# A change to a kernel

A Trainium2 kernel in Tile for eight cores. Each change is traced through the code before it is run; then its result is given, and at the end why.

## The inputs

From the reference program:

~~~python
kernel_name = 'mk_conv_preact_d2_conv_nchw384_f32d79'
~~~

The reference program's inputs, by name, type and shape, before any split over the cores:

~~~text
x: bfloat16 [16, 384, 32, 32]
L0_conv_qkv_w: bfloat16 [1152, 384]
L0_conv_proj_w: bfloat16 [384, 384]
L0_conv_proj_b: bfloat16 [384]
L1_conv_weight_coord: bfloat16 [1, 4, 2]
L1_conv_radius: bfloat16 [1, 4, 1, 1]
L1_conv_weights: bfloat16 [1, 384, 4]
~~~

## The kernel

This version passes the check below. Parts that the changes do not touch are left out, as marked.

~~~python
import concourse.bass as bass
from concourse.bass import OrderedEngineSet
import concourse.tile as tile
from concourse import mybir
from concourse.libnrt import PhysicalAddress, logical_to_physical_core_id, get_dma_mask_from_physical
BF = mybir.dt.bfloat16
F32 = mybir.dt.float32
I32 = mybir.dt.int32
AF = mybir.ActivationFunctionType
OP = mybir.AluOpType
AX = mybir.AxisListType
ET = mybir.EngineType
SCALE = 32 ** -0.5
EPS = 1e-5
def input_shard_spec():
    return {"x": (("core_a", "core_b", "hbm"), None, None, None)}
def free_range(ap):
    step = ap.ap[0][0]
    lo = ap.offset % step
    return lo, lo + sum((n - 1) * st for st, n in ap.ap[1:]) + 1
class Engine:
    def __init__(self, clock, eng, kind):
        self.clock, self.eng, self.kind = clock, eng, kind
    def __getattr__(self, op):
        real = getattr(self.eng, op)
        if op.startswith("dma") or op not in Clock.OPS:
            return real
        def call(*a, **k):
            r = real(*a, **k)
            if self.clock.on:
                self.clock.account(self.kind, op, a, k)
            return r
        return call
class Clock:
    OPS = {"matmul", "transpose", "tensor_copy", "tensor_scalar", "tensor_tensor", "scalar_tensor_tensor", "activation", "copy",
           "bn_stats", "bn_aggr", "tensor_mul", "tensor_add", "tensor_sub", "reciprocal", "reduce_sum", "memset", "affine_select", "iota"}
    def __init__(self, nc):
        self.nc, self.on = nc, True
        self.t = dict(pe=0.0, dve=0.0, pool=0.0, act=0.0)
        self.written, self.read, self.need = {}, {}, {}
        self.slots = {"misc": [None] * 2, "s": [None] * 3}
        self.mark = 0.0
        self.tensor, self.vector = Engine(self, nc.tensor, "pe"), Engine(self, nc.vector, "dve")
        self.gpsimd, self.scalar = Engine(self, nc.gpsimd, "pool"), Engine(self, nc.scalar, "act")
    def __getattr__(self, name):
        return getattr(self.nc, name)
    def release(self, tile):
        return 0.0 if tile is None else self.read.get(tile, 1e12)
    def soonest(self, pool):
        return min(self.release(x) for x in self.slots[pool])
    def take(self, pool, ap):
        held = self.slots[pool]
        m = min(range(len(held)), key=lambda n: self.release(held[n]))
        r = self.release(held[m])
        self.need[ap.name] = r if r < 1e12 else 0.0
        held[m] = ap.name
# ... lines 57 to 98 left out
def kernel(tc, ins, outs):
# ... lines 100 to 106 left out
    with ExitStack() as es:
        cp = es.enter_context(tc.tile_pool(name="const", bufs=1))
        wp = es.enter_context(tc.tile_pool(name="work", bufs=2))
        pp = es.enter_context(tc.tile_pool(name="pt", bufs=17))
        sps = es.enter_context(tc.psum_pool(name="sps", bufs=3))
        mps = es.enter_context(tc.psum_pool(name="mps", bufs=2))
        es.enter_context(tc.manual_schedule(engines={ET.PE, ET.Activation, ET.DVE}))
        every = nc.dram_tensor("every_dram", [8, 3, 128, 1024], BF).ap()
        outsb = [None, None]
        nc.scalar.preload_act_table_set("natural_log_exp_and_others")
        xs = [cp.tile([128, 3, 1024], BF, name=f"x{i}", tag=f"x{i}") for i in range(2)]
        wq_nat = cp.tile([128, 9, 384], BF, name="wq_nat", tag="wq_nat")
        pj_nat = cp.tile([128, 3, 384], BF, name="pj_nat")
        xv = [x[i].rearrange("(cb c) h w -> c cb (h w)", c=128) for i in range(2)]
        wqv = qkv_w.rearrange("(ob o) c -> o ob c", o=128)
        for cb in (0, 2, 1):
            nc.sync.dma_start(out=xs[0][:, cb, :], in_=xv[0][:, cb, :])
        for ob in (0, 3, 1, 4, 2, 5):
# ... lines 125 to 127 left out
        pb = cp.tile([128, 3], BF, name="pb")
        wcb = cp.tile([128, 8], BF, name="wcb")
        rdb = cp.tile([128, 4], BF, name="rdb")
        wnat = cp.tile([128, 384, 4], BF, name="wnat")
        wT4 = cp.tile([128, 384], BF, name="wT4")
        warm = cp.tile([128, 512], BF, name="warm", tag="esum")
        nc.vector.memset(warm[:], 0.0)
        ident = cp.tile([128, 128], BF, name="ident")
# ... lines 136 to 138 left out
        gav = cp.tile([128, 3, 384], BF, name="gav")
# ... lines 140 to 150 left out
        vt = [cp.tile([128, 8, 12, 33], BF, name=f"v{i}", tag=f"v{i}") for i in range(2)]
# ... lines 152 to 158 left out
        pbf = cp.tile([128, 3], F32, name="pbf")
        rr = cp.tile([128, 4], F32, name="rr")
        nc.sync.dma_start(out=wcb[:], in_=wco.rearrange("a b c -> (a b c)").partition_broadcast(128))
        nc.sync.dma_start(out=rdb[:], in_=rad.rearrange("a b c d -> (a b c d)").partition_broadcast(128))
        sel = cp.tile([128, 4, 128], BF, name="sel")
# ... lines 164 to 166 left out
        wrow = cp.tile([128, 4, 384], BF, name="wrow")
        nc.gpsimd.tensor_copy(wrow[:], wnat[:].rearrange("q c p -> q p c"))
        wT = cp.tile([128, 3, 1152], BF, name="wT", tag="wT")
        pT = cp.tile([128, 3, 384], BF, name="pT")
        def warm_pe(n, alloc=None, src=None):
            ps = (alloc or misc)([128, 512])
            src = warm[:] if src is None else src
            for _ in range(n):
                nc.tensor.matmul(ps[:], lhsT=src[:, 0:128], rhs=src, start=True, stop=True)
            clock.read[ps[:].name] = clock.t["pe"]
        def misc(shape, dt=F32):
            t = mps.tile(shape, dt, name="misc", tag="misc")
            clock.take("misc", t[:])
            return t
        def big(shape, dt=F32):
            t = sps.tile(shape, dt, name="s", tag="s")
            clock.take("s", t[:])
            return t
        def wtrans(dst, nat, ob, alloc=misc, eng=None):
            ps = alloc([128, 3, 128], BF)
            for cb in range(3):
                nc.tensor.transpose(ps[:, cb, :], nat[:, ob, cb * 128:(cb + 1) * 128], ident[:])
            yield 200
            if eng is nc.scalar:
                nc.scalar.copy(dst[:, :, ob * 128:(ob + 1) * 128], ps[:])
            else:
                nc.vector.tensor_copy(dst[:, :, ob * 128:(ob + 1) * 128], ps[:])
        def stat_tile(nblk):
            return wp.tile([128, 3, nblk, 6], F32, name="bnst", tag=f"bnst{nblk}")
        pres = {}
        def gn_pre(st, mv, hl, cbs=(0, 1, 2), on=nc):
            for cb in cbs:
                on.vector.bn_aggr(out=mv[:, cb, 0:2], in_=st[:, cb, :, :])
            on.vector.tensor_mul(mv[:, :, 2:3], mv[:, :, 0:1], mv[:, :, 0:1])
            on.vector.tensor_scalar(out=hl[:, 0], in0=mv[:], scalar1=1.0 / 12.0, scalar2=None, op0=OP.mult)
            on.vector.scalar_tensor_tensor(out=hl[:, 1], in0=mv[:], scalar=1.0 / 12.0, in1=hl[:, 0], op0=OP.mult, op1=OP.subtract)
        def gn_finish(st, name, alloc=misc, cbs=(0, 1, 2), mv=None, raw=False):
            if mv is None:
                mv = wp.tile([128, 3, 3], F32, name="bnmv")
            hl = wp.tile([128, 2, 3, 3], BF, name="bnhl")
            gn_pre(st, mv, hl, cbs)
            pres[name] = (mv, hl)
            yield ("d", 2)
            ps = alloc([128, 3, 2])
            blocks = [(0, 0), (1, 0), (0, 1), (1, 1), (2, 1), (1, 2), (2, 2)]
            seq = [(k, ob, e) for e in range(2) for k, ob in blocks]
            for m, (k, ob, e) in enumerate(seq):
                lhsT = gav[:, k, ob * 128:(ob + 1) * 128]
                nc.tensor.matmul(ps[:, ob, :], lhsT=lhsT, rhs=hl[:, e, k, 0:2], start=(m == 0), stop=False, skip_group_check=True)
                if not (raw and k == 2):
                    nc.tensor.matmul(ps[:, ob, 1:2], lhsT=lhsT, rhs=hl[:, e, k, 2:3], start=False, stop=(m == len(seq) - 1),
                                     skip_group_check=True)
            yield 400
            g = cp.tile([128, 3, 2], F32, name=f"g_{name}")
            nm = cp.tile([128, 3, 1], F32, name=f"nm_{name}")
            var = wp.tile([128, 3, 1], F32, name="bnvar")
            m2 = wp.tile([128, 3, 1], F32, name="bnm2")
            nc.vector.tensor_scalar(out=nm[:], in0=ps[:, :, 0:1], scalar1=-1.0, scalar2=None, op0=OP.mult)
            nc.vector.tensor_mul(m2[:], nm[:], ps[:, :, 0:1])
            nc.vector.tensor_add(var[:], m2[:], ps[:, :, 1:2])
            nc.vector.tensor_scalar(out=var[:], in0=var[:], scalar1=0.0, scalar2=EPS, op0=OP.max, op1=OP.add)
            nms[name] = nm
            yield ("d", 2)
            nc.scalar.activation(out=var[:], in_=var[:], func=AF.Ln)
            nc.scalar.activation(out=g[:, :, 1:2], in_=var[:], func=AF.Exp, scale=-0.5)
            gs[name] = g
        gs, nms = {}, {}
        xn = [None, None]
        qt = [cp.tile([128, 3, 1024], BF, name=f"q{i}", tag=f"q{i}") for i in range(2)]
        kt = [cp.tile([128, 3, 1024], BF, name=f"k{i}", tag=f"k{i}") for i in range(2)]
        stats_b = []
        def gn1_stats(i):
            st = stat_tile(2)
            stats_b.append(st)
            for cb in range(3):
                for h in range(2):
                    nc.vector.bn_stats(out=st[:, cb, h, :], in_=xs[i][:, cb, h * 512:(h + 1) * 512])
                    yield
        def gn1(i, alloc=misc, first=False):
            st = stat_tile(2)
            mv = wp.tile([128, 3, 3], F32, name="bnmv")
# ... lines 248 to 250 left out
            if first:
                junk = wp.tile([128, 1024], BF, name="junk", tag="xn", bufs=1)
# ... lines 253 to 273 left out
            xn[i] = wp.tile([128, 3, 1024], BF, name="xn", tag="xn", bufs=1)
            for h in range(2):
                for cb in range(3):
                    nc.vector.tensor_scalar(out=xn[i][:, cb, h * 512:(h + 1) * 512], in0=xs[i][:, cb, h * 512:(h + 1) * 512],
                                            scalar1=nms[f"a{i}"][:, cb, 0:1], scalar2=g[:, cb, 1:2], op0=OP.add, op1=OP.mult)
        def qk_unit(i, dst, ob, off, h, alloc=misc, eng=None):
            ps = alloc([128, 512])
            for cb in range(3):
                nc.tensor.matmul(ps[:], lhsT=wT[:, cb, off + ob * 128: off + (ob + 1) * 128],
                                 rhs=xn[i][:, cb, h * 512:(h + 1) * 512], start=(cb == 0), stop=(cb == 2))
                yield 263
            if eng is nc.scalar:
                nc.scalar.copy(dst[:, ob, h * 512:(h + 1) * 512], ps[:])
            else:
                nc.vector.tensor_copy(dst[:, ob, h * 512:(h + 1) * 512], ps[:])
        def v_unit(i, mb):
            ps = misc([128, 384])
            for cb in range(3):
                nc.tensor.matmul(ps[:], lhsT=xn[i][:, cb, mb * 128:(mb + 1) * 128], rhs=wT[:, cb, 768:1152],
                                 start=(cb == 0), stop=(cb == 2))
            yield 600
            nc.vector.tensor_copy(vt[i][:, mb, :, 0:32], ps[:].rearrange("m (h d) -> m h d", d=32))
        rec = [cp.tile([128, 4, 3, 2, 4], F32, name=f"rec{i}") for i in range(2)]
        def qk_mm(i, nq, ob, mp):
            s2 = [big([128, 2, 2, 256]) for _ in range(2)]
            for k in range(2):
                mb = 2 * mp + k
                for h in range(4):
                    nc.tensor.matmul(s2[h // 2][:, h % 2, k, :], lhsT=kt[i][32 * h:32 * h + 32, ob, mb * 128:(mb + 1) * 128],
                                     rhs=qt[i][32 * h:32 * h + 32, ob, nq * 256:(nq + 1) * 256], start=True, stop=True)
            return s2
        def av_mm(i, nq, ob, mp, p2, acc):
            for j in range(4):
                for k in range(2):
                    mb = 2 * mp + k
                    for nb in range(2):
                        nc.tensor.matmul(acc[:, nb, j, :], lhsT=p2[j // 2][:, j % 2, k, nb * 128:(nb + 1) * 128],
                                         rhs=vt[i][:, mb, 4 * ob + j, :], start=(mb == 0 and j == 0 and nb == 0),
                                         stop=(mb == 7 and j == 3 and nb == 1), skip_group_check=True)
                if j % 2:
                    progress[(i, nq, ob)] = progress.get((i, nq, ob), 0) + 1
                    yield 200
        def av_group(i, nq, ob, ps):
            acc = misc([128, 2, 4, 33])
            for mp in range(4):
                yield from av_mm(i, nq, ob, mp, ps[mp], acc)
            av_fin(i, nq, ob, acc)
            if ob == 2:
                post_quarter(i, nq)
        atoks, progress = {}, {}
        def av_fin(i, nq, ob, acc):
            if ob == 0:
                atoks[(i, nq)] = wp.tile([128, 2, 384], BF, name="atok", tag="atok")
            atok = atoks[(i, nq)]
            r = rec[i][:, nq, ob]
            nc.vector.reciprocal(out=r, in_=acc[:, :, :, 32])
            nc.vector.tensor_tensor(
                out=atok[:, :, ob * 128:(ob + 1) * 128].rearrange("p a (b d) -> p a b d", d=32),
                in0=acc[:, :, :, 0:32], in1=r.unsqueeze(3).to_broadcast([128, 2, 4, 32]), op=OP.mult)
        aTs, x1ps = {}, {}
        def at_unit(i, nq, alloc=misc):
            atok = atoks[(i, nq)]
            ps = alloc([128, 3, 256], BF)
            for cb in range(3):
                for nb in range(2):
                    nc.tensor.transpose(ps[:, cb, nb * 128:(nb + 1) * 128], atok[:, nb, cb * 128:(cb + 1) * 128], ident[:])
            yield 450
            if True:
                aTs[(i, nq)] = wp.tile([128, 3, 256], BF, name="aT", tag="aT")
            nc.vector.tensor_copy(aTs[(i, nq)][:], ps[:])
        x1 = [cp.tile([128, 3, 1024], BF, name=f"x1_{i}", tag=f"x1_{i}") for i in range(2)]
        st2 = {}
        def proj_unit(i, nq, obs, alloc=misc):
            aT = aTs[(i, nq)]
            if i not in st2:
                st2[i] = wp.tile([128, 3, 4, 6], F32, name="st2", tag="st2")
            if obs[0] == 0:
                x1ps[(i, nq)] = wp.tile([128, 3, 256], BF, name="x1p", tag="x1p")
# ... lines 352 to 359 left out
            for n, ob in enumerate(obs):
                nc.vector.scalar_tensor_tensor(out=x1[i][:, ob, sl], in0=ps[:, n, :], scalar=pbf[:, ob:ob + 1],
                                               in1=xs[i][:, ob, sl], op0=OP.add, op1=OP.add)
                nc.vector.tensor_copy(x1p[:, ob, :].rearrange("c (t r w) -> c t r w", t=2, w=16),
                                      x1[i][:, ob, sl].rearrange("c (r t w) -> c t r w", t=2, w=16))
        def x1_stats(i, nq, obs):
            for ob in obs:
                nc.vector.bn_stats(out=st2[i][:, ob, nq, :], in_=x1[i][:, ob, nq * 256:(nq + 1) * 256])
        pbd = cp.tile([128, 3, 128], BF, name="pbd")
        ones_n = cp.tile([128, 256], BF, name="ones_n")
        nc.gpsimd.memset(ones_n[:], 1.0)
        xp = cp.tile([128, 8, 4, 384], BF, name="xp")
        tz = cp.tile([128, 4, 2, 18, 21], BF, name="tz")
        def build_toeplitz():
# ... lines 374 to 378 left out
            pi = cp.tile([128, 1], I32, name="pi")
            nc.gpsimd.iota(pi[:], pattern=[[0, 1]], base=0, channel_multiplier=1)
            pf = cp.tile([128, 1], F32, name="pf")
            nc.gpsimd.tensor_copy(pf[:], pi[:])
            ki = cp.tile([128, 8], I32, name="ki")
            nc.gpsimd.iota(ki[:], pattern=[[-16, 8]], base=-16, channel_multiplier=1)
            kf = cp.tile([128, 8], F32, name="kf")
# ... lines 386 to 390 left out
            cf = cp.tile([128, 1], F32, name="cf")
            nc.gpsimd.tensor_scalar(out=cf[:], in0=rf, scalar1=-16.0, scalar2=None, op0=OP.mult)
            nc.gpsimd.tensor_add(cf[:], cf[:], pf[:])
            wcf = cp.tile([128, 8], F32, name="wcf")
            nc.gpsimd.tensor_copy(wcf[:], wcb[:])
            dci = cp.tile([128, 2, 21], I32, name="dci")
            nc.gpsimd.iota(dci[:], pattern=[[5, 2], [-1, 21]], base=0, channel_multiplier=0)
            dri = cp.tile([128, 18], I32, name="dri")
            nc.gpsimd.iota(dri[:], pattern=[[-1, 18]], base=5, channel_multiplier=0)
            dc = cp.tile([128, 42], F32, name="dc")
            dr = cp.tile([128, 18], F32, name="dr")
# ... lines 402 to 405 left out
            def side(d, n, woff, sgn, name):
                pen = cp.tile([128, n], F32, name=f"pen{name}")
                nc.gpsimd.tensor_mul(pen[:], d[:], d[:])
                nc.gpsimd.tensor_scalar(out=pen[:], in0=pen[:], scalar1=30.0, scalar2=1e30, op0=OP.is_gt, op1=OP.mult)
                a = cp.tile([128, 4, n], F32, name=f"side{name}")
                b = cp.tile([128, 4, n], F32, name=f"sideb{name}")
# ... lines 412 to 424 left out
            for p in range(4):
                for j in range(2):
                    tf = wp.tile([128, 18, 21], F32, name="tf", tag="tf", bufs=1)
# ... lines 428 to 431 left out
            jci = cp.tile([128, 11], I32, name="jci")
            nc.gpsimd.iota(jci[:], pattern=[[1, 11]], base=-5, channel_multiplier=0)
            jc = cp.tile([128, 11], F32, name="jc")
# ... lines 435 to 438 left out
            for p in range(4):
                nc.gpsimd.tensor_scalar(out=kk[:, p, 0:11], in0=kc[:, p, :], scalar1=kr[:, p, 0:1], scalar2=0.0,
                                        op0=OP.add, op1=OP.max)
        kk = cp.tile([128, 4, 128], BF, name="kk")
        nc.gpsimd.memset(kk[:], 0.0)
        inr = cp.tile([128, 32], BF, name="inr")
        nc.gpsimd.memset(inr[:], 1.0)
        nc.gpsimd.affine_select(out=inr[:], in_=inr[:], compare_op=OP.is_ge, fill=0.0, base=-5, pattern=[[1, 32]], channel_multiplier=1)
        nc.gpsimd.affine_select(out=inr[:], in_=inr[:], compare_op=OP.is_ge, fill=0.0, base=36, pattern=[[-1, 32]], channel_multiplier=-1)
        ecn = cp.tile([128, 3, 1024], BF, name="ecn")
        def ones_conv():
            yield ("d", 6)
            ps = misc([128, 4, 32])
            for p in range(4):
                nc.tensor.matmul(ps[:, p, :], lhsT=kk[:, p, :], rhs=inr[:], start=(p == 0), stop=(p == 3), skip_group_check=True)
            yield 130
            o1 = cp.tile([128, 4, 32], BF, name="o1")
            nc.vector.tensor_copy(o1[:], ps[:])
            prod = cp.tile([128, 4, 32, 32], BF, name="prod", tag="outsb0")
            for p in range(4):
                nc.gpsimd.tensor_tensor(out=prod[:, p], in0=o1[:, p, :].unsqueeze(2).to_broadcast([128, 32, 32]),
                                        in1=inr[:].unsqueeze(1).to_broadcast([128, 32, 32]), op=OP.mult)
            yield ("d", 14)
            esum = cp.tile([128, 1024], BF, name="esum", tag="esum")
            esums.append(esum)
            for h in range(2):
                ps = misc([128, 16, 32])
                for p in range(4):
                    nc.tensor.matmul(ps[:], lhsT=sel[:, p, :], rhs=prod[:, p, h * 16:(h + 1) * 16, :], start=(p == 0), stop=(p == 3))
# ... lines 468 to 470 left out
            for h in range(2):
                for cb in range(3):
                    ps = misc([128, 512])
                    nc.tensor.matmul(ps[:], lhsT=wT4[:, cb * 128:(cb + 1) * 128], rhs=esum[:, h * 512:(h + 1) * 512], start=True, stop=True)
                    yield 263
                    nc.vector.tensor_copy(ecn[:, cb, h * 512:(h + 1) * 512], ps[:])
                    yield ("d", 1)
        def xt_unit(i, tl):
            x1p = x1ps[(i, tl // 2)]
            ps = misc([128, 384], BF)
            for cb in range(3):
                nc.tensor.transpose(ps[:, cb * 128:(cb + 1) * 128], x1p[:, cb, (tl % 2) * 128:(tl % 2 + 1) * 128], ident[:])
            yield 220
            if clock.t["pool"] > clock.t["dve"] + 2500:
                nc.vector.tensor_tensor(out=xp[:, tl], in0=ps[:].unsqueeze(1).to_broadcast([128, 4, 384]), in1=wrow[:], op=OP.mult)
                return
            xr = wp.tile([128, 384], BF, name="xr", tag="xr")
            nc.vector.tensor_copy(xr[:], ps[:])
            nc.gpsimd.tensor_tensor(out=xp[:, tl], in0=xr[:].unsqueeze(1).to_broadcast([128, 4, 384]), in1=wrow[:], op=OP.mult)
        def conv_mms(ps, half, lhs, tis=(0, 1, 2, 3), on=nc, first=True, row0=0):
            o = ps.rearrange("c (r w) -> c r w", w=32)
            seq = []
            for ti in tis:
                lo, hi = max(8 * ti - 5, 16 * half), min(8 * ti + 13, 16 * half + 16)
                if lo < hi:
                    for tj in range(2):
                        for p in range(4):
                            seq.append((ti, tj, p, lo, hi))
            cost = 0
            for n, (ti, tj, p, lo, hi) in enumerate(seq):
                c0 = 11 * tj
                on.tensor.matmul(o[:, lo - 16 * half - row0:hi - 16 * half - row0, c0:c0 + 21], lhsT=lhs(ti * 2 + tj, p),
                                 rhs=tz[:, p, tj, lo - (8 * ti - 5):hi - (8 * ti - 5), :],
                                 start=first, stop=(n == len(seq) - 1), skip_group_check=True)
                first = False
                cost += max(30, (hi - lo) * 21 * 0.513)
                if cost > 300:
                    yield cost
                    cost = 0
            yield cost
        cvs = {}
        def conv_early(i, cb, step2, alloc=misc):
            if cb == 0 and not step2:
                cvs[i] = cp.tile([128, 3, 512], F32, name=f"cv{i}", tag="wq_nat")
            ps = alloc([128, 512])
            yield from conv_mms(ps[:], 0, lambda tl, p: xp[:, tl, p, cb * 128:(cb + 1) * 128], (2,) if step2 else (0, 1))
            if step2:
                nc.vector.tensor_add(cvs[i][:, cb, 352:512], cvs[i][:, cb, 352:512], ps[:, 352:512])
            else:
                nc.vector.tensor_copy(cvs[i][:, cb, :], ps[:])
        def finish_rows(i, cb, half, src, c0=0, c1=512):
            g, nm = gs[f"b{i}"], nms[f"b{i}"]
            sl = slice(half * 512 + c0, half * 512 + c1)
            ut = wp.tile([128, 512], F32, name="u0", tag="u0")
            u = ut[:, 0:c1 - c0]
            nc.vector.scalar_tensor_tensor(out=u, in0=ecn[:, cb, sl], scalar=nm[:, cb, 0:1], in1=src,
                                           op0=OP.mult, op1=OP.add)
            dst = outsb[i][:, cb, sl] if i == 0 else outsb[i][:, half, cb, c0:c1]
            nc.vector.scalar_tensor_tensor(out=dst, in0=u, scalar=g[:, cb, 1:2],
                                           in1=x1[i][:, cb, sl], op0=OP.mult, op1=OP.add)
        def conv_late(i, cb, alloc=misc):
            ps = alloc([128, 512])
            yield from conv_mms(ps[:], 1, lambda tl, p: xp[:, tl, p, cb * 128:(cb + 1) * 128])
            finish_rows(i, cb, 1, ps[:])
        flags = {}
        ones1 = cp.tile([128, 1], BF, name="ones1")
        nc.vector.memset(ones1[:], 1.0)
        def check_rows(i, alloc=misc):
            r = rec[i][:].rearrange("p a b c d -> p (a b c d)")
            t1 = wp.tile([128, 96], F32, name="ck1", bufs=1)
            t2 = wp.tile([128, 96], BF, name="ck2", bufs=1)
            nc.vector.tensor_scalar(out=t1[:], in0=r, scalar1=1e-25, scalar2=None, op0=OP.is_ge)
            nc.vector.scalar_tensor_tensor(out=t2[:], in0=r, scalar=1e25, in1=t1[:], op0=OP.is_le, op1=OP.mult)
            yield ("d", 2)
            ps = alloc([1, 96])
            nc.tensor.matmul(ps[:], lhsT=ones1[:], rhs=t2[:], start=True, stop=True)
            yield 60
            fi = cp.tile([1, 1], I32, name=f"flag{i}")
            with nc.allow_low_precision("a whole number up to 12288"):
                nc.vector.reduce_sum(out=fi[:], in_=ps[:], axis=AX.X)
            yield ("d", 2)
            flags[i] = nc.values_load(fi[0:1, 0:1], engines=[ET.PE, ET.Activation, ET.DVE], min_val=0, max_val=128 * 96)
        class Serial:
            def __init__(self, sem):
                self.sem, self.n, self.last = sem, 0, None
                self.engs = OrderedEngineSet([ET.PE, ET.Activation, ET.DVE])
                self.regs = nc.alloc_registers(sem.name, engines=self.engs)
                nc.regs_mov(self.regs, 0)
                self.rebase(0)
                self.tensor, self.vector, self.scalar = (SerialEngine(self, e) for e in (nc.tensor, nc.vector, nc.scalar))
            def rebase(self, n):
                if n:
                    nc.regs_alu(self.regs, self.regs, n, op=OP.add)
                self.base, self.n, self.last = nc.snap(self.regs, min_val=0, max_val=60000), 0, None
            def wait(self, eng):
                if not (eng is nc.tensor and self.last is eng) and not (eng is self.last and self.n == 0):
                    eng.wait_ge(self.sem, self.base + self.n)
                self.last = eng
            def loop(self, count, body):
                self.rebase(self.n)
                with nc.Fori(0, count, 1, engines=self.engs) as it:
                    self.rebase(0)
                    body(it)
                    self.rebase(self.n)
                self.rebase(0)
        class SerialEngine:
            def __init__(self, order, eng):
                self.order, self.eng = order, eng
            def __getattr__(self, op):
                def call(*a, **k):
                    self.order.wait(self.eng)
                    getattr(self.eng, op)(*a, **k).then_inc(self.order.sem, 1)
                    self.order.n += 1
                return call
        rmx = cp.tile([128, 2], F32, name="rmx")
        rdn = cp.tile([128, 2], F32, name="rdn")
        hmask = cp.tile([128, 4], F32, name="hmask")
# ... lines 588 to 592 left out
        def redo(i):
            bank = misc([128, 512])
            m32 = bank[:]
            m16 = m32.bitcast(BF)
            wflat = wnat[:].rearrange("p a b -> p (a b)")
            pflat = pj_nat[:].rearrange("p a b -> p (a b)")
            at, aT, qm = wflat[:, 0:384], wflat[:, 384:768].rearrange("p (a b) -> p a b", a=3), wflat[:, 768:896]
            pr, pts, x1r = esums[0][:], pflat[:, 0:1024], pflat[:, 0:768].rearrange("p (a b) -> p a b", a=3)
            x1r = (last_x1p[0] if i else x1ps[(0, 3)])
            steps, fin = tc.alloc_semaphore(f"redo_steps{i}"), tc.alloc_semaphore(f"redo_fin{i}")
            ds = bass.ds
            finished = {}
            with tc.If(flags[i] < 128 * 96):
                with tc.tile_critical(name=f"redo{i}", done=finished):
                    clock.on = False
                    se = Serial(steps)
                    def tokens(t):
                        def block(ob):
                            def head(h):
                                hd = ob * 4 + h
                                se.vector.tensor_scalar(out=qm, in0=qt[i][:, ds(ob, 1), ds(t * 128, 128)].rearrange("p a b -> p (a b)"),
                                                        scalar1=hmask[:, ds(h, 1)], scalar2=None, op0=OP.mult)
                                def scores(k):
                                    se.tensor.matmul(m32, lhsT=qm, rhs=kt[i][:, ds(ob, 1), k * 512:(k + 1) * 512].rearrange("p a b -> p (a b)"),
                                                     start=True, stop=True)
                                for k in range(2):
                                    scores(k)
                                    se.vector.reduce_max(out=rmx[:, k:k + 1], in_=m32, axis=AX.X)
                                se.vector.tensor_tensor(out=rmx[:, 0:1], in0=rmx[:, 0:1], in1=rmx[:, 1:2], op=OP.max)
                                se.vector.tensor_scalar(out=rmx[:, 0:1], in0=rmx[:, 0:1], scalar1=-SCALE, scalar2=None, op0=OP.mult)
                                for k in range(2):
                                    scores(k)
# ... lines 625 to 633 left out
                                se.vector.reciprocal(out=rdn[:, 0:1], in_=rdn[:, 0:1])
                                se.vector.tensor_scalar(out=at[:, ds(hd * 32, 32)], in0=m32[:, 0:32], scalar1=rdn[:, 0:1], scalar2=None, op0=OP.mult)
                            se.loop(4, head)
                        se.loop(3, block)
# ... lines 638 to 640 left out
                        def project(ob):
                            for kb in range(3):
                                se.tensor.matmul(m32[:, 0:128], lhsT=pT[:, kb, ds(ob * 128, 128)], rhs=aT[:, kb, :], start=(kb == 0), stop=(kb == 2))
                            se.vector.scalar_tensor_tensor(
                                out=x1[i][:, ds(ob, 1), ds(t * 128, 128)].rearrange("p a b -> p (a b)"), in0=m32[:, 0:128], scalar=pbf[:, ds(ob, 1)],
                                in1=xs[i][:, ds(ob, 1), ds(t * 128, 128)].rearrange("p a b -> p (a b)"), op0=OP.add, op1=OP.add)
                        se.loop(3, project)
                    def quarter_again(q):
                        for cb in range(3):
                            src = x1[i][:, cb, ds(q * 256, 256)]
                            se.vector.bn_stats(out=st2[i][:, cb, ds(q, 1), :].rearrange("p a b -> p (a b)"), in_=src)
                            se.vector.tensor_copy(x1r[:, cb, :].rearrange("c (t r w) -> c t r w", t=2, w=16), src.rearrange("c (r t w) -> c t r w", t=2, w=16))
                        for t in range(2):
                            for cb in range(3):
                                se.tensor.transpose(m16[:, cb * 128:(cb + 1) * 128], x1r[:, cb, t * 128:(t + 1) * 128], ident[:])
                            se.vector.tensor_tensor(out=xp[:, ds(q * 2 + t, 1)].rearrange("p a b c -> p (a b) c"),
                                                    in0=m16[:, 0:384].unsqueeze(1).to_broadcast([128, 4, 384]), in1=wrow[:], op=OP.mult)
                    def rows_again(cb):
                        for step2 in range(2 - i):
                            for _ in conv_mms(m32, 0, lambda tl, p: xp[:, tl, p, ds(cb * 128, 128)], (2,) if step2 else (0, 1), se):
                                pass
                            dst = cvs[i][:, ds(cb, 1), :].rearrange("p a b -> p (a b)")
                            if step2:
                                dst = cvs[i][:, ds(cb, 1), 352:512].rearrange("p a b -> p (a b)")
                                se.vector.tensor_add(dst, dst, m32[:, 352:512])
                            else:
                                se.vector.tensor_copy(dst, m32)
# ... lines 668 to 671 left out
                    nc.vector.nop().then_inc(fin, 1)
                    tiles = [bank, wnat, pj_nat, esums[0], rmx, rdn, hmask, qt[i], kt[i], vt[i], ident, pT, pbf, xs[i], x1[i], st2[i],
                             xp, wrow, tz, cvs[i]]
                    tiles.append(x1r)
                    clock.on = True
                    clock.read[m32.name] = t["pe"]
                    finished[(fin, 1)] = [t[:] for t in tiles]
# ... lines 679 to 682 left out
        def open_exchange(outs_, n):
            return colst.enter_context(tc.collective(replica_groups=groups, shared_outs=outs_, sems=n))
        pieces = []
        def route(arm):
            r = arm.logical % 8
            root = logical_to_physical_core_id(arm.logical - r, arm.node_id_4)
            return r, root
        def arrivals(arm):
            return sum(bin(get_dma_mask_from_physical(logical_to_physical_core_id(arm.logical + q, arm.node_id_4), arm.pa.phys)).count("1")
                       for q in range(1, 8))
        def send(arm, root, dst, src, sem):
            pa = PhysicalAddress.from_phys(root, node_id=arm.node_id_4)
            col[0].remote_dma(dst, src, remote_sem=sem, pid=pa.pnc, routing_id=pa.rid,
                              dma_engine_mask=get_dma_mask_from_physical(arm.pa.phys, root))
        def send_a():
            for arm in tc.SwitchCoreId([ET.Pool, ET.SP], n=128):
                r, root = route(arm)
                if r == 0:
                    col[0].wait_entry_barrier(synchronizes=[every])
                    col[0].wait_inc(col[0].sems[0], arrivals(arm), acquire=[every])
                    for cb in range(3):
                        nc.sync.dma_start(out=outv[0, cb, :, 0, :], in_=outsb[0][:, cb, :])
                        nc.sync.dma_start(out=outr[0, cb, 1:8], in_=every[1:8, cb])
                else:
                    send(arm, root, every[r].rearrange("cb c f -> c cb f"), outsb[0][:], col[0].sems[0])
        def store_b(q, piece):
            h, cb, c0, c1 = piece
            (nc.scalar if q % 2 else nc.sync).dma_start(out=outv[1, cb, :, q, h * 512 + c0:h * 512 + c1], in_=(landing[q] if q else outsb[1])[:, h, cb, c0:c1])
        def send_b(k, piece, which):
            h, cb, c0, c1 = piece
            collect = [(m + 1, pieces[m]) for m in which]
            for arm in tc.SwitchCoreId([ET.Pool, ET.SP, ET.Activation], n=128):
                r, root = route(arm)
                if r == 0:
                    store_b(0, piece)
                    if collect:
                        acq = {m: [landing[q][:, p[0], p[1], p[2]:p[3]] for q in range(1, 8)] for m, p in collect}
                        col[0].wait_entry_barrier(synchronizes=[a for v in acq.values() for a in v])
                        for m, p in collect:
                            col[0].wait_inc(col[0].sems[m], arrivals(arm), acquire=acq[m])
                            for q in range(1, 8):
                                store_b(q, p)
                else:
                    send(arm, root, landing[r][:, h, cb, c0:c1], outsb[1][:, h, cb, c0:c1], col[0].sems[k])
        def run(gen):
            for _ in gen:
                pass
# ... lines 730 to 739 left out
        def add(name, gen):
            bulk.append((name, gen))
        def chain(name, gen, prio=0, delay=0):
            chains[prio].append([max(t["pe"] + delay, clock.mark), name, gen, None, order[0]])
            order[0] += 1
        def pick(force=False):
            if hot and all(("v", hot[0][0][1], mb) in done for mb in range(8)):
                return hot.popleft()
            for prio in range(2):
                for c in sorted(chains[prio], key=lambda c: c[4]):
                    if (c[0] <= t["pe"] or force) and (c[3] is None or c[3] in done and (force or done[c[3]] <= t["pe"])):
                        chains[prio].remove(c)
                        return (c[1], c[2], prio, c[4])
                if prio == 0 and bulk:
                    return bulk.popleft()
            return None
        def step(force=False, until=1e15):
            while True:
                for it in side:
                    if it[0] <= t["pe"]:
                        clock.mark = 0.0
                        if next(it[1], 0) == 0:
                            side.remove(it)
                        it[0] = clock.mark
                        break
                if cur[0] is None:
                    if clock.soonest("misc") + 150 > until:
                        return False
                    cur[0] = pick(force)
                    if cur[0] is None:
                        return False
                it = cur[0]
                clock.mark = 0.0
                try:
                    c = next(it[1])
                except StopIteration:
                    done[it[0]] = clock.mark
                    cur[0] = None
                    continue
                if isinstance(c, tuple):
                    cur[0] = None
                    prio = it[2] if len(it) > 2 else 0
                    gate = c[1] if c[0] == "u" else None
                    chains[prio].append([clock.mark, it[0], it[1], gate, it[3]])
                    continue
                return True
        def settle():
            it, cur[0] = cur[0], None
            while it is not None:
                clock.mark = 0.0
                try:
                    c = next(it[1])
                except StopIteration:
                    done[it[0]] = clock.mark
                    return
                if isinstance(c, tuple):
                    chains[it[2]].append([clock.mark, it[0], it[1], c[1] if c[0] == "u" else None, it[3]])
                    return
        def ensure(name):
            while name not in done:
                if not step() and not step(True):
                    raise AssertionError(name)
        def fill(until):
            while t["pe"] < until - 120 and step(until=until):
                pass
        def lazy(f, *a):
            def g():
                yield from f(*a)
            return g()
# ... lines 809 to 812 left out
        for ob in (1, 2):
# ... lines 814 to 818 left out
        for ob in range(3):
            add(("q", 0, ob, 1), lazy(qk_unit, 0, qt[0], ob, 0, 1))
        for ob in range(3):
            add(("pt", ob), lazy(wtrans, pT, pj_nat, ob))
        def image_b():
            yield from gn1_stats(1)
            chain("gn1b", image_b2())
        def image_b2():
            yield from gn1(1)
            for ob in range(3):
                for h in range(2):
                    add(("q", 1, ob, h), lazy(qk_unit, 1, qt[1], ob, 0, h))
                    add(("k", 1, ob, h), lazy(qk_unit, 1, kt[1], ob, 384, h))
            for mb in range(8):
                add(("v", 1, mb), lazy(v_unit, 1, mb))
        def quarter(i, nq):
# ... lines 835 to 841 left out
            yield ("d", 1)
            x1_stats(i, nq, (0, 1))
            yield from proj_unit(i, nq, (2,))
            yield ("d", 1)
            x1_stats(i, nq, (2,))
            yield ("d", 1)
            if i == 0 and nq == 3:
                yield from check_rows(0)
                yield ("u", ("ce", 0, 1))
                yield ("u", "ones")
# ... lines 852 to 854 left out
            if i == 1:
                yield ("u", ("late", 0) if nq else ("redo", 0))
            yield from xt_unit(i, 2 * nq)
            yield ("d", 1)
            yield from xt_unit(i, 2 * nq + 1)
            done[("xt", i, nq)] = clock.mark
            if nq == 1:
                chain(("ce", i, 0), convs_early(i, False), 1)
            if nq == 2 and i == 0:
                chain(("ce", i, 1), convs_early(i, True), 1)
        def convs_early(i, step2):
            if step2:
                yield ("u", ("ce", i, 0))
            for q in ((2,) if step2 else (0, 1)):
                yield ("u", ("xt", i, q))
            for cb in range(3):
                yield from conv_early(i, cb, step2)
                yield ("d", 0)
        def convs_late(i):
            yield from gn_finish(st2[i], f"b{i}")
            yield ("d", 1)
            outsb[i] = cp.tile([128, 3, 1024], BF, name="outsb0", tag="outsb0")
            for cb in range(3):
                finish_rows(i, cb, 0, cvs[i][:, cb, :])
                yield ("d", 1)
            yield ("u", ("xt", i, 3))
            for cb in range(3):
                yield from conv_late(i, cb)
                if cb == 2:
                    done[("late", 0)] = clock.mark
                yield ("d", 1)
            tags = ["q0", "k0", "v0", "x0", "xn", "wT", "land7"]
            for q, t in enumerate(tags):
                landing[q + 1] = (wp if t == "xn" else cp).tile([128, 2, 3, 512], BF, name=f"land{q}", tag=t, **(dict(bufs=1) if t == "xn" else {}))
            col.append(open_exchange([every] + [landing[q][:] for q in range(1, 8)], 7))
            send_a()
        def post_quarter(i, nq):
            if i == 1 and nq == 3:
                return
            chain(("pq", i, nq), quarter(i, nq), 0, 300)
        def at_blocks(cbs):
            ps = misc([128, len(cbs), 256], BF)
            for n, cb in enumerate(cbs):
                for nb in range(2):
                    nc.tensor.transpose(ps[:, n, nb * 128:(nb + 1) * 128], atoks[(1, 3)][:, nb, cb * 128:(cb + 1) * 128], ident[:])
            nc.vector.tensor_copy(aTs[(1, 3)][:, cbs[0]:cbs[-1] + 1, :], ps[:])
        pairs = [(i, nq, ob, mp) for i in range(2) for nq in range(4) for ob in range(3) for mp in range(4)]
        group = []
        last = None
        for u, (i, nq, ob, mp) in enumerate(pairs):
            if u >= 8:
                g2 = u // 4 - 2
                key = (g2 // 12, g2 // 3 % 4, g2 % 3)
                while progress.get(key, 0) < 2 * mp + 2:
                    if not step() and not step(True):
                        raise AssertionError(key)
            ensure(("q", i, ob, nq // 2))
# ... lines 912 to 914 left out
            for s in range(2):
                p = pp.tile([128, 2, 2, 256], BF, name="p", tag="p")
# ... lines 917 to 925 left out
            fill(until - 900)
            group.append(p2)
            if u >= 92:
                if mp == 0:
                    while hot:
                        step(True)
                    settle()
                    last = misc([128, 2, 4, 33])
                else:
                    run(av_mm(i, nq, ob, mp - 1, group[mp - 1], last))
            elif mp == 3:
                hot.append((("av", i, nq, ob), av_group(i, nq, ob, group)))
                group = []
            fill(until)
            if u == 93:
                settle()
                aTs[(1, 3)] = wp.tile([128, 3, 256], BF, name="aT", tag="aT")
                at_blocks((0, 1))
        while step(True):
            pass
        pj = big([128, 4, 256])
        for ob in range(3):
            nc.tensor.matmul(pj[:, ob, :], lhsT=ident[:], rhs=xs[1][:, ob, 768:1024], start=(ob != 1), stop=False, skip_group_check=True)
            nc.tensor.matmul(pj[:, ob, :], lhsT=pbd[:, ob, :], rhs=ones_n[:], start=False, stop=False, skip_group_check=True)
            for kb in range(2):
                nc.tensor.matmul(pj[:, ob, :], lhsT=pT[:, kb, ob * 128:(ob + 1) * 128], rhs=aTs[(1, 3)][:, kb, :],
                                 start=False, stop=False, skip_group_check=True)
        run(av_mm(1, 3, 2, 3, group[3], last))
        av_fin(1, 3, 2, last)
        outsb[1] = cp.tile([128, 2, 3, 512], BF, name="outsb1", tag="x1_0")
        at_blocks((2,))
        ck = check_rows(1)
        next(ck)
        for ob in range(3):
            nc.tensor.matmul(pj[:, ob, :], lhsT=pT[:, 2, ob * 128:(ob + 1) * 128], rhs=aTs[(1, 3)][:, 2, :],
                             start=False, stop=(ob > 0), skip_group_check=True)
        x1p = wp.tile([128, 3, 256], BF, name="x1p", tag="x1p")
        last_x1p.append(x1p)
        for ob in range(3):
            nc.scalar.copy(x1[1][:, ob, 768:1024], pj[:, ob, :])
            nc.gpsimd.tensor_copy(x1p[:, ob, :].rearrange("c (t r w) -> c t r w", t=2, w=16),
                                  x1[1][:, ob, 768:1024].rearrange("c (r t w) -> c t r w", t=2, w=16))
        run(ck)
        x1_stats(1, 3, (0, 1, 2))
        redo(1)
        band = misc([128, 3, 160])
        for cb in range(3):
            run(conv_mms(band[:, cb, :], 0, lambda tl, p: xp[:, tl, p, cb * 128:(cb + 1) * 128], (2,), first=(cb == 0), row0=11))
        gn = gn_finish(st2[1], "b1")
        next(gn)
        nc.vector.tensor_add(cvs[1][:, :, 352:512], cvs[1][:, :, 352:512], band[:])
        run(gn)
        xrs = []
        for t in range(2):
            ps = misc([128, 384], BF)
            for cb in range(3):
                nc.tensor.transpose(ps[:, cb * 128:(cb + 1) * 128], x1p[:, cb, t * 128:(t + 1) * 128], ident[:])
            xr = wp.tile([128, 384], BF, name="xr", tag="xr")
            nc.scalar.copy(xr[:], ps[:])
            xrs.append(xr)
        late = [big([128, 2, 512]) for _ in range(2)]
        late = [late[0][:, 0, :], late[0][:, 1, :], late[1][:, 0, :]]
        xcols = [(lambda tl, p, cb=cb: xp[:, tl, p, cb * 128:(cb + 1) * 128]) for cb in range(3)]
        for cb in range(3):
            run(conv_mms(late[cb], 1, xcols[cb], (1, 2)))
        pieces += [(0, 0, 0, 512), (0, 1, 0, 512), (0, 2, 0, 512), (1, 0, 0, 512), (1, 1, 0, 512), (1, 2, 0, 512)]
        for k, p in enumerate(pieces):
            h, cb, c0, c1 = p
            if k == 2:
                for t in range(2):
                    nc.vector.tensor_tensor(out=xp[:, 6 + t], in0=xrs[t][:].unsqueeze(1).to_broadcast([128, 4, 384]), in1=wrow[:], op=OP.mult)
            if h:
                run(conv_mms(late[cb], 1, xcols[cb], (3,), first=False))
            finish_rows(1, cb, h, late[cb][:, c0:c1] if h else cvs[1][:, cb, c0:c1], c0, c1)
            send_b(k + 1, p, [[], [0, 1], [2], [3], [4], [5]][k])
        colst.close()
~~~

## The check

Each version is built for the chip and then run in the instruction-level simulator with its race detector on. The run must end, and the outputs must be finite and agree with the reference within bounds. A version can fail by a data race, a semaphore race, a deadlock, NaN or inf, wrong values, a read of memory that it has not written, or a refusal by the build. The simulator fills memory that was never written with NaN and refuses most reads of bytes that still belong to an earlier tile. Tile gives a tile its slot at its first write; tiles of one tag take their slots in the order in which the code first writes them, while other ready work may be reordered; a deadlock over slots is found when the kernel is built.

## Change 1, to the kernel above

~~~diff
--- before.py
+++ after.py
@@ -535,12 +535,12 @@
         flags = {}
         ones1 = cp.tile([128, 1], BF, name="ones1")
         nc.vector.memset(ones1[:], 1.0)
-        def check_rows(i, alloc=misc):
+        def check_rows(i, alloc=misc, on=nc.vector):
             r = rec[i][:].rearrange("p a b c d -> p (a b c d)")
             t1 = wp.tile([128, 96], F32, name="ck1", bufs=1)
             t2 = wp.tile([128, 96], BF, name="ck2", bufs=1)
-            nc.vector.tensor_scalar(out=t1[:], in0=r, scalar1=1e-25, scalar2=None, op0=OP.is_ge)
-            nc.vector.scalar_tensor_tensor(out=t2[:], in0=r, scalar=1e25, in1=t1[:], op0=OP.is_le, op1=OP.mult)
+            on.tensor_scalar(out=t1[:], in0=r, scalar1=1e-25, scalar2=1e25, op0=OP.max, op1=OP.min)
+            on.tensor_tensor(out=t2[:], in0=t1[:], in1=r, op=OP.is_equal)
             yield ("d", 2)
             ps = alloc([1, 96])
             nc.tensor.matmul(ps[:], lhsT=ones1[:], rhs=t2[:], start=True, stop=True)
@@ -943,19 +943,23 @@
                 at_blocks((0, 1))
         while step(True):
             pass
+        run(av_mm(1, 3, 2, 3, group[3], last))
+        av_fin(1, 3, 2, last)
+        ck = check_rows(1, on=nc.gpsimd)
+        next(ck)
         pj = big([128, 4, 256])
-        for ob in range(3):
+        def pj_early(ob):
             nc.tensor.matmul(pj[:, ob, :], lhsT=ident[:], rhs=xs[1][:, ob, 768:1024], start=(ob != 1), stop=False, skip_group_check=True)
             nc.tensor.matmul(pj[:, ob, :], lhsT=pbd[:, ob, :], rhs=ones_n[:], start=False, stop=False, skip_group_check=True)
             for kb in range(2):
                 nc.tensor.matmul(pj[:, ob, :], lhsT=pT[:, kb, ob * 128:(ob + 1) * 128], rhs=aTs[(1, 3)][:, kb, :],
                                  start=False, stop=False, skip_group_check=True)
-        run(av_mm(1, 3, 2, 3, group[3], last))
-        av_fin(1, 3, 2, last)
+        pj_early(0)
+        pj_early(1)
+        at_blocks((2,))
+        pj_early(2)
+        next(ck)
         outsb[1] = cp.tile([128, 2, 3, 512], BF, name="outsb1", tag="x1_0")
-        at_blocks((2,))
-        ck = check_rows(1)
-        next(ck)
         for ob in range(3):
             nc.tensor.matmul(pj[:, ob, :], lhsT=pT[:, 2, ob * 128:(ob + 1) * 128], rhs=aTs[(1, 3)][:, 2, :],
                              start=False, stop=(ob > 0), skip_group_check=True)
@@ -966,15 +970,23 @@
             nc.gpsimd.tensor_copy(x1p[:, ob, :].rearrange("c (t r w) -> c t r w", t=2, w=16),
                                   x1[1][:, ob, 768:1024].rearrange("c (r t w) -> c t r w", t=2, w=16))
         run(ck)
-        x1_stats(1, 3, (0, 1, 2))
+        for ob in range(3):
+            nc.vector.bn_stats(out=st2[1][:, ob, 3, :], in_=pj[:, ob, :])
         redo(1)
-        band = misc([128, 3, 160])
-        for cb in range(3):
+        late = [big([128, 2, 512]) for _ in range(2)]
+        band = late[1][:, 1, 0:480].rearrange("p (a b) -> p a b", a=3)
+        late = [late[0][:, 0, :], late[0][:, 1, :], late[1][:, 0, :]]
+        def band_mms(cb):
             run(conv_mms(band[:, cb, :], 0, lambda tl, p: xp[:, tl, p, cb * 128:(cb + 1) * 128], (2,), first=(cb == 0), row0=11))
+        def band_add(cb):
+            nc.vector.tensor_add(cvs[1][:, cb, 352:512], cvs[1][:, cb, 352:512], band[:, cb, :])
+        band_mms(0)
         gn = gn_finish(st2[1], "b1")
         next(gn)
-        nc.vector.tensor_add(cvs[1][:, :, 352:512], cvs[1][:, :, 352:512], band[:])
+        band_add(0)
         run(gn)
+        band_mms(1)
+        band_mms(2)
         xrs = []
         for t in range(2):
             ps = misc([128, 384], BF)
@@ -983,8 +995,6 @@
             xr = wp.tile([128, 384], BF, name="xr", tag="xr")
             nc.scalar.copy(xr[:], ps[:])
             xrs.append(xr)
-        late = [big([128, 2, 512]) for _ in range(2)]
-        late = [late[0][:, 0, :], late[0][:, 1, :], late[1][:, 0, :]]
         xcols = [(lambda tl, p, cb=cb: xp[:, tl, p, cb * 128:(cb + 1) * 128]) for cb in range(3)]
         for cb in range(3):
             run(conv_mms(late[cb], 1, xcols[cb], (1, 2)))
@@ -996,6 +1006,8 @@
                     nc.vector.tensor_tensor(out=xp[:, 6 + t], in0=xrs[t][:].unsqueeze(1).to_broadcast([128, 4, 384]), in1=wrow[:], op=OP.mult)
             if h:
                 run(conv_mms(late[cb], 1, xcols[cb], (3,), first=False))
+            if cb and not h:
+                band_add(cb)
             finish_rows(1, cb, h, late[cb][:, c0:c1] if h else cvs[1][:, cb, c0:c1], c0, c1)
             send_b(k + 1, p, [[], [0, 1], [2], [3], [4], [5]][k])
         colst.close()
~~~

### Trace

1. The diff, in order.
 - `check_rows` gains `on=nc.vector`. Its two ops become max/min into `t1` (tag ck1) and `is_equal` of `t1` and `rec` into `t2` (tag ck2).
 - The tail: `av_mm(1,3,2,3)`, `av_fin` and the first `next(ck)` (on gpsimd) move ahead of `pj`. The early matmuls become `pj_early(ob)` around `at_blocks((2,))`. A second `next(ck)` is added, which takes a misc bank, and `outsb[1]` moves down.
 - `x1_stats` becomes `bn_stats` straight from `pj` into `st2[1][:, ob, 3, :]`.
 - `late` (tag s) is created earlier. `band` becomes 480 columns of `late[1]`'s second half instead of a misc tile. Band matmuls and adds are split by cb.
 - The old `late` lines are deleted.
 - `band_add(1)` and `band_add(2)` enter the pieces loop.

2. Does the new check keep its meaning? For 1e-25 <= r <= 1e25, max then min returns r itself in an fp32 `t1`, so `is_equal` gives 1. A small or negative r gives 1e-25, which differs; +inf gives 1e25, which differs; NaN never equals `t1`. The count over 128 x 96 = 12288 ones is as before. `t2` in bf16 holds 0 or 1 exactly.

3. Are the gpsimd operands legal? `r`, `t1` and `t2` are SBUF tiles, and the Trainium skill's GPSIMD page bars that engine only from PSUM. `is_gt` with two scalars and `tensor_tensor` already run there in printed lines. The Trainium skill does not list comparison ops for a two-input add-like instruction, so `is_equal` there is a small residual uncertainty. Both ops work on the same partitions, so each core reads what it wrote itself; Tile supplies the semaphores from `reciprocal` on VectorE to the gpsimd reads.

4. Does the reordered PE queue form a cycle? PE order: the last av matmuls, `pj_early(0)`, `pj_early(1)`, two transposes for cb 2, `pj_early(2)`, the ones matmul, three closing pj matmuls. VectorE order: `av_fin`, copy of the cb 2 block into `aTs[(1,3)]`, later `reduce_sum`. The ones matmul waits for gpsimd, which waits for `reciprocal` in `av_fin`, which waits only for earlier av matmuls. The closing matmuls wait for the aT copy, which waits for earlier transposes. Every edge points backward.

5. Misc slots (2): `last`, at_blocks' tile, ck's tile, redo's bank, gn's tile, then the two transposes. at_blocks((2,)) transposes what `av_fin` writes, so `last` has had its last read by then and does not hold a slot against it; the preceding `at_blocks((0,1))` and filler work have finished being read by code order. ck's tile can take `last`'s slot after `av_fin`. ck's tile is read by `reduce_sum` before redo's bank is written. No third live tile is required.

6. Are `pj` sums intact? `[128,4,256]` fp32 is 4 KiB, two banks: ob 0 and 1 in the first, ob 2 in the second. ob 0 has start True; ob 1 has start False after it, with its columns' bits cleared, so its first matmul overwrites; ob 2 starts its own bank. at_blocks writes a misc bank between and clears nothing here. `pj_early` reads `aTs[(1,3)]` for kb 0 and 1, written at u == 93; kb 2 is read only after `at_blocks((2,))`. The sums match the old ones.

7. `bn_stats` from `pj`: input [128,256] fp32 in PSUM, one PSUM tensor input, output six fp32 in SBUF. VectorE may read PSUM. `pj` holds x plus bias plus projection, the same value that `nc.scalar.copy` rounds into `x1`, so statistics differ only by bf16 rounding. ScalarE also reads these banks. Could both read at once? The Trainium skill's PSUM page calls that a collision even for two reads; Tile's bank tracker serializes two engines on one bank within a tensor, which closes it. If redo's branch is taken, `quarter_again` overwrites `st2` from the corrected `x1`, after these writes by program order and the listed tile `st2[i]`.

8. s slots (3 of two banks each): `pj`, `late[0]`, `late[1]`. Now `late[1]` is first written by `band_mms(0)`, before `late[0]`. Is that a slot inversion? Slots go at first write, so `late[1]` simply takes one first. The score tiles are finished with once their exps, on which the last av matmuls depend, are done. Even with `pj` still held, two slots remain for two tiles, and no later `big` is called.

9. Band geometry: `late[1][:,1,0:480]` lies in that tile's second bank, 1920 of 2048 bytes. For ti = 2, half 0: lo = 11, hi = 16, row0 = 11, so rows 0 to 4 of 32 columns = 160. tj 0 covers columns 0 to 20, tj 1 covers 11 to 31: every column is written, so no NaN remains. cb 0 starts and clears the whole bank; cb 1 and 2 use start False onto columns 160 to 479 with bits clear and overwrite first, then accumulate. No other start targets this bank afterwards: `late[cb]` for cb 2 is `late[1][:,0,:]`, the other bank, and `first_mm` clears only one 2 KiB bank.

10. Does `band_add(0)` collide with `band_mms(1)`? They share the bank and tile, so Tile's tracker orders them. VectorE: `gn_pre`, `band_add(0)`, gn's normal ops; PE: band 0, gn matmuls, band 1, band 2. Of the PE work listed, `band_add(0)` waits only for band 0; band 1 waits for `band_add(0)`. No cycle.

11. Do the delayed adds arrive in time? Pieces k = 0, 1, 2 are h = 0 with cb 0, 1, 2. cb 0 was added earlier; at k = 1 and 2 `band_add(cb)` precedes `finish_rows`, which reads `cvs[1][:, cb, 0:512]`. Pieces 3 to 5 have h = 1 and skip it. Each is added once. At k = 2 xp 6 and 7 are written; band used xp 4 and 5, so its contents are untouched.

12. Left-out `account` and `proj_unit` do not bear on these orders as printed. `outsb[1]` is still first written in `finish_rows(1, ...)`, after image 0's last reads of `x1[0]`, so moving its tile call changes no slot order.

13. Weighing: no fault follows from the printed lines. The riskiest new access is the band living in `late[1]`'s spare bank; `first=(cb == 0)` with the separate 2 KiB zero region closes it. The gpsimd `is_equal` is the only legality doubt. The forecast is a pass.

Verdict before the run: it passes the check (chance of passing: 80 in 100).

### Result

The version was refused by the build.

~~~text
AssertionError: tensor_tensor on nc.gpsimd: is_equal with in0 dt.float32, in1 dt.float32 and out dt.bfloat16 has no Pool-engine datapath: with a floating-point out the Pool engine runs only pow, or add, subtract and mult on floating-point inputs (neuron-cc: NCC_IBIR766 "the Pool engine only supports pow/add/subtract/mult for float TensorTensor", or NCC_IXCG966 / NCC_IXCG083 when in0 is a 32- or 64-bit integer); use nc.vector.tensor_tensor
~~~

## Trying a fix

Step 3 left `is_equal` on gpsimd as a doubt; the message settles it. `ck = check_rows(1, on=nc.gpsimd)` sends `on.tensor_tensor(out=t2[:], in0=t1[:], in1=r, op=OP.is_equal)` to Pool with float32 `t1`, float32 `rec` and bfloat16 `t2`. For a floating-point output, Pool's `tensor_tensor` runs only pow, or add, subtract and mult on floating-point inputs, so the build refuses. The repair is meant to give such a 0 or 1 per value using Pool operations. Two `is_gt` flags against the scalars 1e-25 and 1e25, subtracted, supply that and keep the whole check on gpsimd; moving the comparison to VectorE would undo part of the aim. The other printed gpsimd `tensor_tensor` calls use mult.

~~~diff
--- before.py
+++ after.py
@@ -538,8 +538,9 @@
         def check_rows(i, alloc=misc, on=nc.vector):
             r = rec[i][:].rearrange("p a b c d -> p (a b c d)")
-            t1 = wp.tile([128, 96], F32, name="ck1", bufs=1)
+            t1 = wp.tile([128, 96], BF, name="ck1", bufs=1)
             t2 = wp.tile([128, 96], BF, name="ck2", bufs=1)
-            on.tensor_scalar(out=t1[:], in0=r, scalar1=1e-25, scalar2=1e25, op0=OP.max, op1=OP.min)
-            on.tensor_tensor(out=t2[:], in0=t1[:], in1=r, op=OP.is_equal)
+            on.tensor_scalar(out=t1[:], in0=r, scalar1=1e-25, scalar2=1.0, op0=OP.is_gt, op1=OP.mult)
+            on.tensor_scalar(out=t2[:], in0=r, scalar1=1e25, scalar2=1.0, op0=OP.is_gt, op1=OP.mult)
+            on.tensor_tensor(out=t2[:], in0=t1[:], in1=t2[:], op=OP.subtract)
             yield ("d", 2)
             ps = alloc([1, 96])
~~~

The only `tensor_tensor` left in the check is a subtract of bfloat16 flags, which Pool accepts, and `is_gt` with mult already runs there in `side`. Ordinary reciprocals give 1 - 0 = 1; small, negative and NaN ones give 0 and infinity gives 1 - 1, so 12288 stays the full count. Exactly 1e-25 only asks for a redo. The halved `t1` needs less space. One more modelled operation may shift image 0's order, and the build has not yet judged the later tail. Chance of passing: 80 in 100.

The patched version passed the check.

The run confirms that the build accepts the three operations and that the outputs agree in the simulator; the patched version was not run on a chip. The patch cures the fault for the check: the refused compare is gone and the elementwise part of image 1's check stays on gpsimd. That is not the whole check, as the try put it: the matmul with `ones1` runs on TensorE and `reduce_sum` on VectorE. It gives up the two-operation form, for image 0's VectorE check too. The run did not test the `t1` dtype or the out-of-range cases alone.

## Why change 1 failed

The rule that decides the case comes from the build's message: on the Pool engine the ALU operation, the two-tensor form and the dtypes are judged together, and a two-tensor compare with a floating-point output has no datapath. Before the change both compares ran on `nc.vector`, one as `tensor_scalar` and one as `scalar_tensor_tensor`, so the Pool rule never applied to them. The default call `check_rows(0)` still stays on VectorE.

On a chip. The build refuses this version, so no program exists and nothing reaches a chip.

The trace in hindsight. Step 3 met the fault and weighed it too lightly. It named `is_equal` on the Pool engine as "a small residual uncertainty" while checking the memory, the partitions and the order. Its evidence was `is_gt` with two scalars, which is another instruction form, and `tensor_tensor` calls with another operation. In the printed Pool code the two-tensor calls use mult or add (`op=OP.mult`, `tensor_mul`, `tensor_add`); comparisons appear in `tensor_scalar` and as `affine_select`'s `compare_op`. That difference should have given the doubt more weight, though the rule itself comes from the message.

Step 13 repeated the error: it called the band in `late[1]`'s spare bank the riskiest new access and forecast a pass, while the doubt it set aside was the fault. The patched version keeps the tail's order, the band and the misc tiles as the change wrote them, and they passed in the simulator. Step 2's reading of max, min and `is_equal` holds as arithmetic, but it says nothing of whether the engine has the operation.

To carry over. When a change moves an elementwise op to `nc.gpsimd`, check the ALU op together with the instruction form and the input and output dtypes, not just the memory: a `tensor_tensor` with a floating-point output runs there only with pow, or with add, subtract and mult on floating-point inputs, while the one-input `tensor_scalar` compare was accepted.
